# A change to a kernel

A Trainium2 kernel in raw Bass. Each change is traced through the code before it is run; then its result is given, and at the end why.

## The inputs

From the reference program:

~~~python
kernel_name = 'mk_recurrent_d1_jaxref_r8_0c49fc'
~~~

The reference program's inputs, by name, type and shape:

~~~text
L0_attn_x: float32 [2, 512, 512]
L0_attn_wq_a: float32 [192, 512]
L0_attn_q_norm_w: float32 [192]
L0_attn_wq_b: float32 [6144, 192]
L0_attn_wkv_a: float32 [128, 512]
L0_attn_kv_norm_w: float32 [64]
L0_attn_wkv_b: float32 [8192, 64]
L0_attn_wo: float32 [512, 4096]
L0_ffn_W_base: float32 [512, 512]
L0_ffn_b_base: float32 [512]
L0_ffn_W_router: float32 [8, 512]
L0_ffn_lora_A: float32 [8, 16, 512]
L0_ffn_lora_B: float32 [8, 512, 16]
~~~

## The kernel

This version passes the check below. Parts that the changes do not touch are left out, as marked.

~~~python
import concourse.bass as bass
from concourse import mybir
from contextlib import ExitStack
f32 = mybir.dt.float32
f32r = mybir.dt.float32r
f16 = mybir.dt.float16
bf16 = mybir.dt.bfloat16
u32 = mybir.dt.uint32
ALU = mybir.AluOpType
ACT = mybir.ActivationFunctionType
AX = mybir.AxisListType
P = 128
B, S, D = 2, 512, 512
NT = B * S // P
KD = D // P
NH, NOPE, ROPE, VD = 32, 128, 64, 128
QL, KL = 192, 64
NE, R = 8, 16
# ... lines 19 to 24 stand in the diff
NI = NP // GP
UPI = GP * B * HP
NU = NI * UPI
SPI = UPI * NQ
NN = NU * NQ
OPI = GP * B
NO = NI * OPI
C1 = QL + KL + ROPE + NE * R + NE
cQ, cC, cK, cH, cL = 0, QL, QL + KL, QL + KL + ROPE, QL + KL + ROPE + NE * R
PS = 1024.0
MASKED = -1e37
CONSTS = 9
wQ = 0
wR = wQ + HP * 256
wK = wR + 2 * HP * ROPE
WAF = wK + HP * KL
wV = 0
wO = wV + HP * KL
WMF = wO + HP * D
def fillers(it, s):
    pair, uu, qt = it * GP + s // 16, (s % 16) // 4, s % 4
    out = []
    if qt == 2 and UPI * it + s // 4 + 3 < NU:
        out.append(("q", UPI * it + s // 4 + 3))
    if uu == 0 and qt == 3 and pair + 1 < NP:
# ... lines 50 to 57 stand in the diff
        out.append(("M", GP * it + M_STEPS.index(s)))
    return out
OUT_STEPS = [7, 8, 11, 12, 15, 16, 17, 20]
M_STEPS = [24, 28]
SWAP = [i ^ 1 for i in range(32)]
START = [("A", 0), ("q", 0), ("q", 1), ("q", 2)]
DRAIN = [("OT", NO - 1)] + [("out", NT * (NI - 1) + t) for t in range(NT)]
RING = {}
for _item in START + [i for it in range(NI) for s in range(SPI) for i in fillers(it, s)] + DRAIN:
    RING[_item] = len(RING)
ORDER = list(RING)
DR = {_item: _n + 1 for _n, _item in enumerate(i for i in ORDER if i[0] != "q")}
RPI = sum(len(fillers(1, s)) for s in range(SPI))
DPI = RPI - UPI
def W(it, value, rate):
    return value if isinstance(it, int) else it * rate + (value - rate)
def attention_kernel(nc, x, w1, wb, lbt, wp, qw, kvw, bb, cosq, sinq, cosk, sink, identd, maskd, identbd,
                     iotad, out):
    ctx = ExitStack()
    with ctx:
        def sb(name, shape, dt=f32):
            return ctx.enter_context(nc.sbuf_tensor(name, shape, dt))
        def sem(name):
            return ctx.enter_context(nc.semaphore(name))
# ... lines 82 to 87 left out
        SQ = sb("SQ", [P, S])
        CK = sb("CK", [P, NQ, ROPE])
        SK = sb("SK", [P, NQ, ROPE])
        qwb = sb("qwb", [P, QL])
        kvwb = sb("kvwb", [P, KL])
# ... lines 93 to 95 left out
        iota = sb("iota", [P, NE])
        lbT = sb("lbT", [P, D])
        kTh, kTl = sb("kTh", [P, B * S], f32r), sb("kTl", [P, B * S], f32r)
        ch, cl = sb("ch", [P, NT, KL], f16), sb("cl", [P, NT, KL], f16)
# ... lines 100 to 104 left out
        with ExitStack() as early:
            wbh, wbl = (early.enter_context(nc.sbuf_tensor(n, [P, KD, D], f32r)) for n in ("wbh", "wbl"))
        acc = sb("acc", [P, NT, D])
        xTh, xTl = sb("xTh", [P, KD, B * S], f32r), sb("xTl", [P, KD, B * S], f32r)
        hwT = sb("hwT", [P, NT, P])
        w1raw = Wbuf[:, 0:KD * C1].rearrange("p (k c) -> p k c", k=KD)
        wbraw = Wbuf[:, KD * D:2 * KD * D].rearrange("p (k c) -> p k c", k=KD)
        QWh = [sb(f"QWh{i}", [P, 2, HP, P], f32r) for i in range(2)]
        QWl = [sb(f"QWl{i}", [P, 2, HP, P], f32r) for i in range(2)]
        q32 = [sb(f"q32_{i}", [P, S]) for i in range(2)]
        qs = [sb(f"qs{i}", [P, S]) for i in range(2)]
        Ph = [sb(f"probsTh{i}", [P, S], f16) for i in range(4)]
        Pl = [sb(f"probsTl{i}", [P, S], f16) for i in range(4)]
        nmax = sb("nmax", [P, 8])
        sums = sb("sums", [P, 4, NQ * HP])
        rinv = sb("rinv", [P, 2, NQ * HP])
        s_x = [sem(f"x{t}") for t in range(NT)]
        s_const, s_kconst, s_wbd = sem("constants_loaded"), sem("latent_constants_loaded"), sem("wb_loaded")
        s_w1d = [sem(f"w1_half{i}_loaded") for i in range(2)]
        s_wa = [sem(f"query_weights{i}_loaded") for i in range(2)]
        s_wm = [sem(f"merge_weights{i}_loaded") for i in range(2)]
# ... lines 126 to 132 stand in the diff
                                              sem("qn_doubled"), sem("kc_ready"), sem("latents_high"))
        s_ms = sem("mean_squares_ready")
        s_qk, s_qkh, s_qkl = sem("kcqn_psum"), sem("kcqn_high"), sem("kcqn_low")
        s_pool = sem("gpsimd_chain")
        s_ed, s_ex = sem("router_gap_ready"), sem("router_exp")
        s_hw, s_wt = sem("lora_hidden_ready"), sem("expert_weights_ready")
        s_sig, s_g = sem("sigmoid_ready"), sem("gate_ready")
        s_full, s_drained = sem("filler_psum"), sem("filler_drained")
        s_hi = sem("filler_high")
        s_wrh, s_wr = sem("rope_weights_high"), sem("rope_weights_split")
        s_sw = [sem(f"q_swapped{i}") for i in range(2)]
        s_qc, s_qv, s_qa, s_qh, s_ql = sem("q_copied"), sem("q_sin"), sem("q_roped"), sem("q_high"), sem("q_low")
        s_S, s_max, s_exp = sem("scores"), sem("row_max"), sem("row_exp")
        s_T, s_ph, s_pl = sem("probsT"), sem("probsT_high"), sem("probsT_low")
        s_PV, s_ri, s_o = sem("latent_out"), sem("row_sums_inverted"), sem("latent_out_normed")
        s_acc, s_acc0 = sem("acc_added"), sem("acc_zeroed")
        s_fin, s_fm, s_fx, s_xr, s_out = (sem("attn_out_final"), sem("gated"), sem("residual_added"),
                                          sem("x_reloaded"), sem("stored"))
        def unit_of(n):
            return n // NQ
        start_ctx = ExitStack()
        def st(name, shape, dt=f32):
            return start_ctx.enter_context(nc.sbuf_tensor(name, shape, dt))
        w1h, w1l = st("w1h", [P, KD, C1], f32r), st("w1l", [P, KD, C1], f32r)
        xin = [st(f"xin{i}", [P, D]) for i in range(4)]
        xn = [st(f"xn{i}", [P, D]) for i in range(2)]
# ... lines 159 to 164 stand in the diff
        ms = st("ms", [P, NT, 2])
        cf = st("cf", [P, NT, KL])
        t2 = st("t2", [P, NT, ROPE])
        top = st("top", [P, NT, 8])
        topi = st("topi", [P, NT, 8], u32)
        idx = st("idx", [P, NT, 2])
        gap = st("gap", [P, NT])
        eg = st("eg", [P, NT])
        p12 = st("p12", [P, 2, NT])
        oh = st("oh", [P, 2, NT, NE])
        kvw_s = st("kvw_s", [P, KL])
        hw = st("hw", [P, NT, NE * R])
# ... lines 177 to 180 left out
        osb = [sb(f"osb{i}", [P, NQ, P]) for i in range(2)]
# ... lines 182 to 185 left out
        out_t = out.rearrange("b (q p) d -> p (b q) d", p=P)
        xres = [Wbuf[:, t * D:(t + 1) * D] for t in range(NT)]
        @block.sync
        def _(sp):
            def load_x(t):
                if t >= 4:
                    sp.wait_ge(s_xn, t - 3)
                sp.dma_start(xin[t % 4][:, :], x_t[:, t, :]).then_inc(s_x[t], 16)
            for t in range(4):
                load_x(t)
            sp.dma_start(CK[:, :, :], cosk).then_inc(s_kconst, 16)
# ... lines 197 to 207 stand in the diff
                else:
                    sp.dma_start(WM[p % 2], wp[pair, :, WAF:WAF + WMF]).then_inc(s_wm[p % 2], 16)
            sp.wait_ge(s_w1l, 2)
            load(0, 0, 0, 0)
            for dst, src in ((CQ, cosq), (SQ, sinq), (identb, identbd), (mask, maskd), (iota, iotad), (lbT, lbt)):
                sp.dma_start(dst[:], src).then_inc(s_const, 16)
            sp.dma_start(bbb[:, :], bb.partition_broadcast(P)).then_inc(s_const, 16)
# ... lines 215 to 221 stand in the diff
            sp.wait_ge(s_wr, 1)
            load(0, 2, 2, 0)
            def swap(it, u):
                i = u % 2
                sp.wait_ge(s_qc, W(it, u + 1, UPI))
                sp.dma_start(qs[i][KL:P:2, :], q32[i][KL + 1:P:2, :]).then_inc(s_sw[i], 16)
                sp.dma_start(qs[i][KL + 1:P:2, :], q32[i][KL:P:2, :]).then_inc(s_sw[i], 16)
            def step(it, k, s):
                for kind, p in fillers(k, s):
                    if kind == "q":
                        swap(it, p)
                for kind, p in fillers(k, s - 3) if s >= 3 else ():
                    if kind in ("A", "M") and p + 2 < NP:
                        sp.wait_ge(s_drained, W(it, DR[kind, p], DPI))
                        if kind == "A":
                            sp.wait_ge(s_wr, W(it, p + 1, GP))
                        nxt = p + 2 if isinstance(it, int) else sp.snap(it * GP + (p + 2 - GP * k))
# ... lines 239 to 241 left out
            with sp.Fori(1, NI - 2) as i:
# ... lines 243 to 247 left out
            sp.wait_ge(s_drained, DR["M", NP - 1])
            sp.dma_start(Wbuf[:, :].rearrange("p (t d) -> p t d", t=NT), x_t).then_inc(s_xr, 16)
            for t in range(NT):
                sp.wait_ge(s_fx, t + 1)
                sp.dma_start(out_t[:, t, :], acc[:, t, :]).then_inc(s_out, 16)
            sp.wait_ge(s_out, 16 * NT)
        @block.tensor
        def _(pe):
            pe.wait_ge(s_id, 16)
            three = ((0, 0), (0, 1), (1, 0))
            def x_transposes(t):
                pe.wait_ge(s_xn, t + 1)
                if t >= 2:
                    pe.wait_ge(s_xl, t - 1)
                for k in range(KD):
                    mm = pe.transpose(bank[t % 2][:, k * P:(k + 1) * P], xn[t % 2][:, k * P:(k + 1) * P], ident[:, :])
                mm.then_inc(s_xt, 1)
            def project(t):
                pe.wait_ge(s_xl, t + 1)
                if t >= 2:
                    pe.wait_ge(s_prc, t - 1)
                n, tok = 0, slice(t * P, (t + 1) * P)
                for k in range(KD):
                    if t == 0 and k % 2 == 0:
                        pe.wait_ge(s_w1l, k // 2 + 1)
                    for a, b in three:
                        mm = pe.matmul(bank[2 + t % 2][:, 0:C1], (xTh, xTl)[a][:, k, tok],
                                       (w1h, w1l)[b][:, k, :], start=(n == 0), stop=(n == 3 * KD - 1))
# ... lines 276 to 286 stand in the diff
                    mm = pe.transpose(bank[4 + t % 2][:, j * P:(j + 1) * P], src, ident[:, :])
                mm.then_inc(s_qk, 1)
            def ring_slot(it, item):
                r = RING[item]
                if r >= 2:
                    kind, i = ORDER[r - 2]
                    if kind == "q":
                        pe.wait_ge(s_qc, W(it, i + 1, UPI))
                    else:
                        pe.wait_ge(s_drained, W(it, DR[kind, i], DPI))
                return rBank[r % 2]
            def absorb(it, p):
# ... lines 299 to 301 left out
                for c in range(2):
                    for h in range(HP):
                        o = (c * HP + h) * KL
                        mm = pe.matmul(dst[:, o:o + KL], w[:, wQ + h * 256 + c * P:wQ + h * 256 + (c + 1) * P],
                                       w[:, wK + h * KL:wK + (h + 1) * KL], start=True, stop=True)
                mm.then_inc(s_full, 1)
            def query(it, u):
                p, b, h = u // 4, (u // 2) % 2, u % 2
                dst = ring_slot(it, ("q", u))
                if u % 4 == 0:
                    pe.wait_ge(s_drained, W(it, DR["A", p], DPI))
                    pe.wait_ge(s_wr, W(it, p + 1, GP))
                h_, l_ = QWh[p % 2], QWl[p % 2]
                cols = slice(b * S, (b + 1) * S)
                work = ((h_, 0, R1), (h_, 0, R2), (l_, 0, R1), (h_, 1, R3), (l_, 1, R3))
                for n, (w, c, r) in enumerate(work):
                    mm = pe.matmul(dst[:, :], w[:, c, h, :], r[:, cols], start=(n == 0), stop=(n == 4))
                mm.then_inc(s_full, 1)
            def merge(it, p):
# ... lines 321 to 323 left out
                for h in range(HP):
                    mm = pe.matmul(dst[h * KL:(h + 1) * KL, :], w[:, wV + h * KL:wV + (h + 1) * KL],
                                   w[:, wO + h * D:wO + (h + 1) * D], start=True, stop=True)
                mm.then_inc(s_full, 1)
            def out_transposes(it, ob):
                dst = ring_slot(it, ("OT", ob))
                pe.wait_ge(s_o, W(it, ob + 1, OPI))
                for q in range(NQ):
# ... lines 332 to 340 left out
                    for a, b in three:
                        mm = pe.matmul(dst[:, :], (OTh, OTl)[a][:, j, t * P:(t + 1) * P], (Mh, Ml)[b][:, j, :],
                                       start=(n == 0), stop=(n == 3 * GP - 1))
                        n += 1
                mm.then_inc(s_full, 1)
            def lora_transposes(it, g):
                dst = ring_slot(it, ("HT", g))
                pe.wait_ge(s_hw, 1)
                for j in range(4):
                    mm = pe.transpose(dst[:, j * P:(j + 1) * P], hw[:, 4 * g + j, :], ident[:, :])
                mm.then_inc(s_full, 1)
# ... lines 352 to 358 stand in the diff
                    for a, b in three:
                        pe.matmul(dst[:, :], (xTh, xTl)[a][:, k, tok], (wbh, wbl)[b][:, k, :],
                                  start=(n == 0), stop=False)
                        n += 1
                pe.matmul(dst[:, :], hwT[:, t, :], lbT[:, :], start=False, stop=True).then_inc(s_full, 1)
            fill = {"HT": lora_transposes, "ffn": linear, "A": absorb, "q": query, "M": merge, "OT": out_transposes, "out": out_project}
            def scores(it, n):
                u, qt = unit_of(n), n % NQ
                b = (u // 2) % 2
                if qt == 0:
                    pe.wait_ge(s_ql, W(it, u + 1, UPI))
# ... lines 370 to 375 left out
            def transposes(it, n):
# ... lines 377 to 379 left out
                for k in range(n % NQ + 1):
                    mm = pe.transpose(tBank[n % 2][:, k * P:(k + 1) * P], Pr[n % 4][:, k * P:(k + 1) * P], ident[:, :])
                mm.then_inc(s_T, 1)
            def times_latents(it, n):
                u, qt = unit_of(n), n % NQ
# ... lines 385 to 387 left out
                    pe.wait_ge(s_o, W(it, ob - 1, OPI))
                dst = oBank[ob % 2][:, (qt * HP + h) * KL:(qt * HP + h + 1) * KL]
                m, last = 0, 3 * (qt + 1) - 1
                for k in range(qt + 1):
                    for a, c in ((Ph, ch), (Ph, cl), (Pl, ch)):
                        mm = pe.matmul(dst, a[n % 4][:, k * P:(k + 1) * P], c[:, b * NQ + k, :],
                                       start=(m == 0), stop=(m == last))
                        m += 1
                mm.then_inc(s_PV, 1)
            x_transposes(0)
            for t in range(NT):
# ... lines 399 to 412 stand in the diff
            def step(it, k, s):
                n = SPI * k + s
                transposes(it, n)
                if n + 2 < NN:
                    scores(it, n + 2)
                for kind, i in fillers(k, s):
                    fill[kind](it, i)
                if n >= 2:
                    times_latents(it, n - 2)
            pe.wait_ge(s_xl, NT)
            pe.wait_ge(s_prc, NT)
            pe.wait_ge(s_const, 16 * CONSTS)
# ... lines 425 to 427 left out
            query(0, 2)
# ... lines 429 to 439 left out
        @block.scalar
        def _(act):
            act.dma_start(ident[:, :], identd).then_inc(s_id, 16)
            for i in range(2):
                act.dma_start(w1raw[:, 2 * i:2 * i + 2, :], w1[:, 2 * i:2 * i + 2, :]).then_inc(s_w1d[i], 16)
            def high_x(t):
                act.wait_ge(s_xt, t + 1)
                act.activation(xTh[:, :, t * P:(t + 1) * P], bank[t % 2][:, :].rearrange("p (k t) -> p k t", k=KD),
                               ACT.Copy).then_inc(s_xh, 1)
            def copy_projection(t):
                act.wait_ge(s_pr, t + 1)
# ... lines 451 to 468 stand in the diff
                src = bank[4 + t % 2]
                for j, dst in enumerate((kTh, R1, R3)):
                    c = act.activation(dst[:, t * P:(t + 1) * P], src[:, j * P:(j + 1) * P], ACT.Copy)
                c.then_inc(s_qkh, 1)
            def high(it, item):
                kind, i = item
                r = RING[item]
                src = rBank[r % 2]
                if kind == "A":
                    act.wait_ge(s_full, W(it, r + 1, RPI))
                    act.activation(QWh[i % 2][:, :, :, 0:KL], src[:, 0:4 * KL].rearrange("p (c h k) -> p c h k", c=2, h=2),
                                   ACT.Copy).then_inc(s_hi, 1)
                if kind == "q":
                    act.wait_ge(s_full, W(it, r + 1, RPI))
                    if i >= 2:
                        act.wait_ge(s_ql, W(it, i - 1, UPI))
                    act.activation(q32[i % 2][:, :], src[:, :], ACT.Copy).then_inc(s_qc, 1)
# ... lines 486 to 488 left out
                if kind == "OT":
                    act.wait_ge(s_full, W(it, r + 1, RPI))
                    act.activation(OTh[:, (i // B) % GP, (i % B) * S:(i % B + 1) * S], src[:, :], ACT.Copy).then_inc(s_hi, 1)
            def high_rope_weights(it, p):
# ... lines 493 to 495 left out
                act.activation(QWh[p % 2][:, :, :, KL:P],
                               WA[p % 2][:, wR:wR + 4 * ROPE].rearrange("p (c h k) -> p c h k", c=2, h=2),
                               ACT.Copy).then_inc(s_wrh, 1)
            def high_query(it, u):
                act.wait_ge(s_qa, W(it, u + 1, UPI))
                if u >= 4:
                    act.wait_ge(s_S, W(it, NQ * (u - 3), SPI))
                act.activation(qh[u % 4][:, :], q32[u % 2][:, :], ACT.Copy).then_inc(s_qh, 1)
            def exps(it, n):
                u, qt = unit_of(n), n % NQ
                w = (qt + 1) * P
                act.wait_ge(s_max, W(it, n + 1, SPI))
                act.activation(Pr[n % 4][:, 0:w], sBank[n % 2][:, 0:w], ACT.Exp, bias=nmax[:, n % 8:n % 8 + 1],
                               scale=1.0, accum_out=sums[:, (u // 2) % 4, qt * HP + u % 2:qt * HP + u % 2 + 1])\
                   .then_inc(s_exp, 1)
            def high_probs(it, n):
                w = (n % NQ + 1) * P
                act.wait_ge(s_T, W(it, n + 1, SPI))
# ... lines 514 to 519 stand in the diff
            high_x(0)
            high_w1(1)
            for t in range(NT):
                if t + 2 < NT:
                    root(t + 2)
# ... lines 525 to 551 stand in the diff
                n = SPI * k + s
                high_probs(it, n)
                for kind, i in fillers(k, s):
                    if kind == "A":
                        high_rope_weights(it, i)
                for item in fillers(k, s - 1) if s else ():
                    if item[0] != "q":
                        high(it, item)
                if n + 2 < NN:
                    exps(it, n + 2)
                for item in fillers(k, s):
                    if item[0] == "q":
                        high(it, item)
                if s % 4 == 3 and UPI * k + s // 4 + 2 < NU:
                    high_query(it, UPI * k + s // 4 + 2)
# ... lines 567 to 573 left out
            for s in range(SPI):
                step(NI - 1, NI - 1, s)
            high(0, DRAIN[0])
            for t in range(NT):
                if t >= 4:
                    act.wait_ge(s_g, t - 3)
                act.activation(Pr[t % 4][:, :], gate[:, t, :], ACT.Sigmoid).then_inc(s_sig, 1)
        @block.gpsimd
        def _(pool):
            chain = [0]
            def link(ins):
# ... lines 585 to 590 stand in the diff
                hi, lo = QWh[p % 2][:, :, :, KL:P], QWl[p % 2][:, :, :, KL:P]
                pool.tensor_tensor(lo, raw, hi.bitcast(f32), ALU.subtract).then_inc(s_wr, 1)
            def rope(it, u):
                i = u % 2
                pool.wait_ge(s_ql, W(it, u, UPI))
                if u % 4 == 3 and u // 4 + 1 < NP:
                    pool.wait_ge(s_wr, W(it, (u + 1) // 4 + 1, GP))
# ... lines 598 to 640 stand in the diff
                        rope_weights(it, i)
                for kind, i in fillers(k, s - 1) if s else ():
                    if kind == "q":
                        rope(it, i)
            for s in range(SPI):
                step(0, 0, s)
            pool.wait_ge(s_full, RING["ffn", NT - 1] + 1)
            pool.memset(acc[:, :, :], 0.0).then_inc(s_acc0, 1)
            with pool.Fori(1, NI - 1) as i:
                for s in range(SPI):
                    step(i, 1, s)
            for s in range(SPI):
                step(NI - 1, NI - 1, s)
            for t in range(NT):
                pool.wait_ge(s_sig, t + 1)
                pool.tensor_tensor(gate[:, t, :], gate[:, t, :], Pr[t % 4][:, :], ALU.mult).then_inc(s_g, 1)
            for t in range(NT):
                if t == 0:
                    pool.wait_ge(s_xr, 16)
                pool.wait_ge(s_fm, t + 1)
                pool.tensor_tensor(acc[:, t, :], acc[:, t, :], xres[t], ALU.add).then_inc(s_fx, 1)
        @block.vector
        def _(dve):
            chain = [0]
            def link(ins):
                chain[0] += 1
                ins.then_inc(s_dv, 1)
                dve.wait_ge(s_dv, chain[0])
# ... lines 669 to 683 stand in the diff
                dve.tensor_tensor(xTl[:, :, tok], bank[t % 2][:, :].rearrange("p (k t) -> p k t", k=KD),
                                  xTh[:, :, tok].bitcast(f32), ALU.subtract).then_inc(s_xl, 1)
            def squares(t):
                dve.wait_ge(s_prc, t + 1)
                dve.tensor_tensor_reduce(qn[:, t, 0:QL], pr[:, t, cQ:cQ + QL], pr[:, t, cQ:cQ + QL], 1.0 / QL, EPS_RMS,
# ... lines 689 to 704 stand in the diff
            def low_w1(i):
# ... lines 706 to 714 stand in the diff
                c = slice(t * P, (t + 1) * P)
                dve.tensor_tensor(kTl[:, c], src[:, 0:P], kTh[:, c].bitcast(f32), ALU.subtract)
                dve.tensor_tensor(R2[:, c], src[:, P:2 * P], R1[:, c].bitcast(f32), ALU.subtract)
                dve.tensor_tensor(R3[KL:P, c], src[KL:P, 2 * P:3 * P], R3[KL:P, c].bitcast(f32), ALU.subtract)\
                   .then_inc(s_qkl, 1)
            def drain(it, item):
                kind, i = item
                r = RING[item]
                src = rBank[r % 2]
                if kind == "A":
                    dve.wait_ge(s_hi, W(it, HI[item] + 1, HPI))
                    dst = QWh[i % 2][:, :, :, 0:KL]
                    dve.tensor_tensor(QWl[i % 2][:, :, :, 0:KL], src[:, 0:4 * KL].rearrange("p (c h k) -> p c h k", c=2, h=2),
                                      dst.bitcast(f32), ALU.subtract).then_inc(s_drained, 1)
                if kind == "M":
                    dve.wait_ge(s_hi, W(it, HI[item] + 1, HPI))
                    dve.scalar_tensor_tensor(out=Ml[:, i % GP, :], in0=src[:, :], scalar=kvs[:, 0:1],
                                             in1=Mh[:, i % GP, :].bitcast(f32), op0=ALU.mult, op1=ALU.subtract)\
                       .then_inc(s_drained, 1)
                if kind == "OT":
                    dve.wait_ge(s_hi, W(it, HI[item] + 1, HPI))
                    j, c = (i // B) % GP, slice((i % B) * S, (i % B + 1) * S)
                    dve.tensor_tensor(OTl[:, j, c], src[:, :], OTh[:, j, c].bitcast(f32), ALU.subtract)\
                       .then_inc(s_drained, 1)
                if kind == "HT":
# ... lines 740 to 742 left out
                if kind == "ffn":
                    dve.wait_ge(s_full, r + 1)
                    dve.tensor_tensor(gate[:, i, :], src[:, :], bbb[:, :], ALU.add).then_inc(s_drained, 1)
                if kind == "out":
# ... lines 747 to 749 left out
                        dve.wait_ge(s_acc0, 1)
                    ins = dve.tensor_tensor(acc[:, t, :], acc[:, t, :], src[:, :], ALU.add)
                    ins.then_inc(s_drained, 1)
                    if i >= NT * (NI - 1):
                        dve.wait_ge(s_drained, DR[item])
                        dve.wait_ge(s_g, t + 1)
                        dve.tensor_tensor(acc[:, t, :], acc[:, t, :], gate[:, t, :], ALU.mult).then_inc(s_fm, 1)
            def first_rope(u):
                i, src = u % 2, rBank[RING["q", u] % 2]
                dve.wait_ge(s_full, RING["q", u] + 1)
                if u >= 2:
# ... lines 761 to 805 stand in the diff
                dve.tensor_tensor(oh[:, j, :, :], row, idx[:, :, j:j + 1].to_broadcast([P, NT, NE]), ALU.is_equal)
            dve.wait_ge(s_ex, 1)
            link(dve.tensor_scalar(p12[:, 1, :], eg[:, :], 1.0, 1.0 / LORA_SCALE, ALU.add, ALU.mult))
            link(dve.reciprocal(p12[:, 0, :], p12[:, 1, :]))
            link(dve.tensor_tensor(p12[:, 1, :], eg[:, :], p12[:, 0, :], ALU.mult))
            for j in range(2):
                ins = dve.tensor_tensor(oh[:, j, :, :], oh[:, j, :, :],
                                        p12[:, j, :].unsqueeze(2).to_broadcast([P, NT, NE]), ALU.mult)
            link(ins)
            dve.tensor_tensor(oh[:, 0, :, :], oh[:, 0, :, :], oh[:, 1, :, :], ALU.add).then_inc(s_wt, 1)
            def row_max(it, n):
                w = (n % NQ + 1) * P
# ... lines 818 to 820 left out
            def low_probs(it, n):
                w = (n % NQ + 1) * P
                dve.wait_ge(s_ph, W(it, n + 1, SPI))
                dve.scalar_tensor_tensor(out=Pl[n % 4][:, 0:w], in0=tBank[n % 2][:, 0:w], scalar=PS,
                                         in1=Ph[n % 4][:, 0:w], op0=ALU.mult, op1=ALU.subtract).then_inc(s_pl, 1)
            def normalise_block(it, ob):
                dve.wait_ge(s_PV, W(it, NQ * HP * (ob + 1), SPI))
                dve.reciprocal(rinv[:, ob % 2, :], sums[:, ob % 4, :]).then_inc(s_ri, 1)
                dve.wait_ge(s_ri, W(it, ob + 1, OPI))
                dve.tensor_tensor(osb[ob % 2][:, :, :].rearrange("p q (h c) -> p (q h) c", h=HP),
                                  oBank[ob % 2][:, :].rearrange("p (m c) -> p m c", c=KL),
                                  rinv[:, ob % 2, :].unsqueeze(2).to_broadcast([P, NQ * HP, KL]), ALU.mult)\
                   .then_inc(s_o, 1)
            def step(it, k, s):
                n = SPI * k + s
                if n + 2 < NN:
                    row_max(it, n + 2)
                for item in fillers(k, s - 1) if s else ():
                    drain(it, item)
# ... lines 840 to 848 stand in the diff
                for s in range(SPI):
                    step(i, 1, s)
            for s in range(SPI):
                step(NI - 1, NI - 1, s)
            normalise_block(0, NO - 1)
            for item in DRAIN:
                drain(0, item)
HI = {}
for _item in RING:
    if _item[0] in ("A", "M", "OT"):
        HI[_item] = len(HI)
HPI = 2 * GP + OPI
_OUTS = [((B, S, D), "float32")]
def _tables():
# ... lines 863 to 869 left out
    cosq = np.concatenate([np.ones((KL, S), np.float32), c2.T], axis=0)
    sinq = np.concatenate([np.zeros((KL, S), np.float32), s2.T], axis=0)
    cosk = (c2 * scale).reshape(NQ, P, ROPE).transpose(1, 0, 2)
    sink = (s2 * scale).reshape(NQ, P, ROPE).transpose(1, 0, 2)
    mask = np.triu(np.full((P, P), MASKED, np.float32), 1)
    return cosq, sinq, cosk, sink, np.eye(P, dtype=np.float32), mask, np.tile(np.arange(NE, dtype=np.float32), (P, 1))
def kernel(**inputs):
# ... lines 877 to 881 left out
    def by_rows(w):
        return w.reshape(KD, P, -1).transpose(1, 0, 2)
    w1 = by_rows(np.concatenate([a["wq_a"].T, a["wkv_a"].T, a["lora_A"].reshape(NE * R, D).T, a["W_router"].T], axis=1))
    wb = by_rows(a["W_base"].T)
    lbt = a["lora_B"].transpose(0, 2, 1).reshape(NE * R, D)
# ... lines 887 to 892 left out
    wkv = a["wkv_b"].reshape(NP, HP, 2, P, KL).transpose(0, 3, 2, 1, 4).reshape(NP, P, 2 * HP * KL)
# ... lines 894 to 902 left out
    for name, v in zip(names, arrays_in):
        v = np.ascontiguousarray(v)
        arrays[f"in_{name}"] = v
        args.append(nc.dram_tensor(f"in_{name}", v.shape, mybir.dt.from_np(v.dtype), kind="ExternalInput").ap())
    args.append(nc.dram_tensor("out_0", _OUTS[0][0], f32, kind="ExternalOutput").ap())
# ... lines 908 to 910 left out
~~~

## The check

Each version is built for the chip and then run in the instruction-level simulator with its race detector on. The run must end, and the outputs must be finite and agree with the reference within bounds. A version can fail by a data race, a semaphore race, a deadlock, NaN or inf, wrong values, a read of memory that it has not written, or a refusal by the build. The simulator fills memory that was never written with NaN and refuses most reads of bytes that still belong to an earlier tile.

## Change 1, to the kernel above

~~~diff
--- before.py
+++ after.py
@@ -19,6 +19,7 @@
 EPS_LN, EPS_RMS = 1e-5, 1e-6
 LORA_SCALE = 32.0 / 16.0
 NQ = S // P
+GT = 2
 HP = 2
 NP = NH // HP
 GP = 2
@@ -50,8 +51,8 @@
         out.append(("A", pair + 1))
     if s % 8 == 5 and OPI * it + s // 8 >= 1:
         out.append(("OT", OPI * it + s // 8 - 1))
-    if s in (2, 3) and it == 0:
-        out.append(("HT", s - 2))
+    if s in (4, 5) and it == 0:
+        out.append(("HT", s - 4))
     if s in OUT_STEPS:
         out.append(("out", NT * (it - 1) + OUT_STEPS.index(s)) if it else ("ffn", OUT_STEPS.index(s)))
     if s in M_STEPS:
@@ -126,7 +127,7 @@
         s_w1h, s_w1l, s_wbh, s_wbl = sem("w1_high"), sem("w1_low"), sem("wb_high"), sem("wb_low")
         s_dv, s_sq = sem("vector_chain"), sem("sqrt_done")
         s_rms = sem("rms_done")
-        s_varq = sem("variance_ready")
+        s_varq, s_rstd, s_eps = sem("variance_ready"), sem("rstd_ready"), sem("eps_set")
         s_xn, s_xt, s_xh, s_xl = sem("xn_ready"), sem("xT_psum"), sem("xT_high"), sem("xT_low")
         s_pr, s_prc = sem("proj_psum"), sem("proj_copied")
         s_id, s_cf, s_qn, s_qd, s_kc, s_ch = (sem("identity_loaded"), sem("latents_normed"), sem("qn_ready"),
@@ -159,6 +160,7 @@
         pr = st("pr", [P, NT, C1])
         qn = st("qn", [P, NT, 256])
         kc = st("kc", [P, NT, KL + ROPE])
+        eps = st("eps", [P, 1])
         stats = st("stats", [P, NT, 6])
         mv = st("mv", [P, NT, 2])
         rstd = st("rstd", [P, NT])
@@ -197,11 +199,9 @@
             sp.dma_start(SK[:, :, :], sink).then_inc(s_kconst, 16)
             sp.dma_start(qwb[:, :], qw.partition_broadcast(P)).then_inc(s_kconst, 16)
             sp.dma_start(kvwb[:, :], kvw.partition_broadcast(P)).then_inc(s_kconst, 16)
-            load_x(4)
-            load_x(5)
             sp.dma_start(wbraw, wb).then_inc(s_wbd, 16)
-            load_x(6)
-            load_x(7)
+            for t in range(4, NT):
+                load_x(t)
             def load(it, p, pair, which):
                 if which == 0:
                     sp.dma_start(WA[p % 2], wp[pair, :, 0:WAF]).then_inc(s_wa[p % 2], 16)
@@ -215,7 +215,7 @@
             for h in range(HP):
                 sp.dma_start(kvcol[h * KL:(h + 1) * KL, :], kvw.rearrange("(c a) -> c a", a=1)).then_inc(s_const, 16)
             load(0, 1, 1, 0)
-            sp.wait_ge(s_wbl, 1)
+            sp.wait_ge(s_wbl, KD)
             load(0, 0, 0, 1)
             load(0, 1, 1, 1)
             sp.wait_ge(s_drained, DR["A", 0])
@@ -276,11 +276,11 @@
                         n += 1
                 mm.then_inc(s_pr, 1)
             def key_query_transposes(t):
-                if t % NQ == 0:
-                    b = t // NQ
-                    pe.wait_ge(s_kc, b + 1)
-                    pe.wait_ge(s_qn, b + 1)
-                    pe.wait_ge(s_qd, b + 1)
+                if t % GT == 0:
+                    g = t // GT
+                    pe.wait_ge(s_kc, g + 1)
+                    pe.wait_ge(s_qn, g + 1)
+                    pe.wait_ge(s_qd, g + 1)
                 if t >= 2:
                     pe.wait_ge(s_qkl, t - 1)
                 for j, src in enumerate((kc[:, t, :], qn[:, t, 0:P], qn[:, t, P:2 * P])):
@@ -352,7 +352,7 @@
             def linear(it, t):
                 dst = ring_slot(it, ("ffn", t))
                 if t == 0:
-                    pe.wait_ge(s_wbl, 1)
+                    pe.wait_ge(s_wbl, KD)
                     pe.wait_ge(s_drained, DR["HT", 1])
                 n, tok = 0, slice(t * P, (t + 1) * P)
                 for k in range(KD):
@@ -399,14 +399,15 @@
                 if t + 1 < NT:
                     x_transposes(t + 1)
                 project(t)
-                if t == NT - 3:
+                if t == 3:
                     key_query_transposes(0)
                     key_query_transposes(1)
-                if t == NT - 2:
+                if t == 5:
                     key_query_transposes(2)
                     key_query_transposes(3)
                     absorb(0, 0)
-            query(0, 0)
+                if t == 6:
+                    query(0, 0)
             query(0, 1)
             for t in range(NQ, NT):
                 key_query_transposes(t)
@@ -451,18 +452,18 @@
                 act.activation(pr[:, t, :], bank[2 + t % 2][:, 0:C1], ACT.Copy).then_inc(s_prc, 1)
             def root(t):
                 act.wait_ge(s_varq, t + 1)
-                act.activation(rstd[:, t:t + 1], mv[:, t, 1:2], ACT.Sqrt).then_inc(s_sq, 1)
+                act.activation(rstd[:, t:t + 1], mv[:, t, 1:2], ACT.Sqrt, bias=eps[:, 0:1]).then_inc(s_sq, 1)
             def high_w1(i):
                 act.wait_ge(s_w1d[i], 16)
                 act.activation(w1h[:, 2 * i:2 * i + 2, :], w1raw[:, 2 * i:2 * i + 2, :], ACT.Copy).then_inc(s_w1h, 1)
-            def rms_roots(b):
-                act.wait_ge(s_ms, b + 1)
-                act.activation(ms[:, b * NQ:(b + 1) * NQ, :], ms[:, b * NQ:(b + 1) * NQ, :], ACT.Sqrt).then_inc(s_rms, 1)
-            def copies(b):
-                ts = slice(b * NQ, (b + 1) * NQ)
-                act.wait_ge(s_cf, b + 1)
+            def rms_roots(g):
+                act.wait_ge(s_ms, g + 1)
+                act.activation(ms[:, g * GT:(g + 1) * GT, :], ms[:, g * GT:(g + 1) * GT, :], ACT.Sqrt).then_inc(s_rms, 1)
+            def copies(g):
+                ts = slice(g * GT, (g + 1) * GT)
+                act.wait_ge(s_cf, g + 1)
                 act.activation(ch[:, ts, :], cf[:, ts, :], ACT.Copy).then_inc(s_ch, 1)
-                act.wait_ge(s_qn, b + 1)
+                act.wait_ge(s_qn, g + 1)
                 act.activation(qn[:, ts, QL:256], qn[:, ts, P:QL], ACT.Copy).then_inc(s_qd, 1)
             def high_kq(t):
                 act.wait_ge(s_qk, t + 1)
@@ -514,6 +515,9 @@
                 if n >= 4:
                     act.wait_ge(s_PV, W(it, n - 3, SPI))
                 act.activation(Ph[n % 4][:, 0:w], tBank[n % 2][:, 0:w], ACT.Copy, scale=PS).then_inc(s_ph, 1)
+            def high_wb(i):
+                act.activation(wbh[:, 2 * i:2 * i + 2, :], wbraw[:, 2 * i:2 * i + 2, :], ACT.Copy).then_inc(s_wbh, 1)
+            act.wait_ge(s_eps, 1)
             root(0)
             root(1)
             high_w1(0)
@@ -525,27 +529,26 @@
                 if t + 1 < NT:
                     high_x(t + 1)
                 copy_projection(t)
-                if t == 1:
+                if t in (0, 1):
                     act.wait_ge(s_wbd, 16)
-                    act.activation(wbh[:, :, :], wbraw, ACT.Copy).then_inc(s_wbh, 1)
-                if t == NQ - 1:
-                    rms_roots(0)
-                if t == NQ:
-                    copies(0)
-                if t == NT - 3:
-                    high_kq(0)
-                    high_kq(1)
-                if t == NT - 2:
-                    high_kq(2)
-                    high_kq(3)
+                    high_wb(t)
+                if t % 2 == 1:
+                    rms_roots(t // 2)
+                if t in (2, 4, 6):
+                    copies(t // 2 - 1)
+                if t in (3, 5):
+                    high_kq(t - 3)
+                    high_kq(t - 2)
+                if t == 5:
                     high_rope_weights(0, 0)
                     high(0, ("A", 0))
-            rms_roots(1)
-            copies(1)
+            copies(3)
             high_query(0, 0)
+            high_kq(4)
+            high_kq(5)
+            high_kq(6)
+            high_kq(7)
             high_query(0, 1)
-            for t in range(NQ, NT):
-                high_kq(t)
             act.wait_ge(s_ed, 1)
             act.activation(eg[:, :], gap[:, :], ACT.Exp).then_inc(s_ex, 1)
             def step(it, k, s):
@@ -585,6 +588,12 @@
                 chain[0] += 1
                 ins.then_inc(s_pool, 1)
                 pool.wait_ge(s_pool, chain[0])
+            def normalise(t):
+                pool.wait_ge(s_rstd, t + 1)
+                if t >= 2:
+                    pool.wait_ge(s_xt, t - 1)
+                pool.tensor_scalar(xn[t % 2][:, :], xin[t % 4][:, :], mv[:, t, 0:1], rstd[:, t:t + 1],
+                                   ALU.subtract, ALU.mult).then_inc(s_xn, 1)
             def rope_weights(it, p):
                 pool.wait_ge(s_wrh, W(it, p + 1, GP))
                 raw = WA[p % 2][:, wR:wR + 4 * ROPE].rearrange("p (c h k) -> p c h k", c=2, h=2)
@@ -598,43 +607,62 @@
                 pool.wait_ge(s_sw[i], W(it, 32 * ((u - 3) // 2 + 1), 32 * UPI // 2))
                 pool.tensor_tensor(q32[i][KL:P, :], q32[i][KL:P, :], CQ[KL:P, :], ALU.mult)
                 pool.tensor_tensor(qs[i][KL:P, :], qs[i][KL:P, :], SQ[KL:P, :], ALU.mult).then_inc(s_qv, 1)
-                pool.wait_ge(s_qv, W(it, u - 2, UPI))
+                pool.wait_ge(s_qv, W(it, u + 1, UPI))
                 pool.tensor_tensor(q32[i][KL:P, :], q32[i][KL:P, :], qs[i][KL:P, :], ALU.add).then_inc(s_qa, 1)
                 low_query(it, u)
-            def keys(b):
-                ts = slice(b * NQ, (b + 1) * NQ)
-                pool.wait_ge(s_prc, (b + 1) * NQ)
+            def keys(g):
+                ts, qs_ = slice(g * GT, (g + 1) * GT), slice(g * GT % NQ, g * GT % NQ + GT)
+                pool.wait_ge(s_prc, (g + 1) * GT)
                 xk = pr[:, ts, cK:cK + ROPE]
                 xe = xk.rearrange("p t (j a) -> p t j a", a=2)
-                se = SK[:, :, :].rearrange("p t (j a) -> p t j a", a=2)
+                se = SK[:, qs_, :].rearrange("p t (j a) -> p t j a", a=2)
                 te = t2[:, ts, :].rearrange("p t (j a) -> p t j a", a=2)
-                pool.tensor_tensor(kc[:, ts, KL:], xk, CK[:, :, :], ALU.mult)
+                pool.tensor_tensor(kc[:, ts, KL:], xk, CK[:, qs_, :], ALU.mult)
                 pool.tensor_tensor(te[:, :, :, 0], xe[:, :, :, 1], se[:, :, :, 0], ALU.mult)
                 link(pool.tensor_tensor(te[:, :, :, 1], xe[:, :, :, 0], se[:, :, :, 1], ALU.mult))
                 pool.tensor_tensor(kc[:, ts, KL:], kc[:, ts, KL:], t2[:, ts, :], ALU.add)
-                pool.wait_ge(s_cf, b + 1)
-                pool.tensor_tensor(kc[:, ts, 0:KL], cf[:, ts, :], kvw_s[:, :].unsqueeze(1).to_broadcast([P, NQ, KL]),
+                pool.wait_ge(s_cf, g + 1)
+                pool.tensor_tensor(kc[:, ts, 0:KL], cf[:, ts, :], kvw_s[:, :].unsqueeze(1).to_broadcast([P, GT, KL]),
                                    ALU.mult).then_inc(s_kc, 1)
-                pool.wait_ge(s_ch, b + 1)
+                pool.wait_ge(s_ch, g + 1)
                 link(pool.tensor_tensor(cl[:, ts, :], cf[:, ts, :], ch[:, ts, :], ALU.subtract))
             def low_query(it, u):
                 pool.wait_ge(s_qh, W(it, u + 1, UPI))
                 pool.tensor_tensor(ql[u % 4][:, :], q32[u % 2][:, :], qh[u % 4][:, :].bitcast(f32), ALU.subtract)\
                     .then_inc(s_ql, 1)
+            def finish_rope(u):
+                i = u % 2
+                if u == 2:
+                    pool.wait_ge(s_hw, 1)
+                pool.wait_ge(s_qc, u + 1)
+                pool.tensor_tensor(qs[i][KL:P, :], qs[i][KL:P, :], SQ[KL:P, :], ALU.mult).then_inc(s_qv, 1)
+                pool.wait_ge(s_qv, u + 1)
+                pool.tensor_tensor(q32[i][KL:P, :], q32[i][KL:P, :], qs[i][KL:P, :], ALU.add).then_inc(s_qa, 1)
+                low_query(0, u)
+            pool.memset(eps[:, :], EPS_LN).then_inc(s_eps, 1)
             pool.wait_ge(s_kconst, 16 * 4)
             link(pool.tensor_scalar(kvw_s[:, :], kvwb[:, :], float(NOPE + ROPE) ** -0.5, 1.0, ALU.mult, ALU.mult))
-            keys(0)
-            pool.wait_ge(s_wbh, 1)
-            pool.tensor_tensor(wbl[:, :, :], wbraw, wbh[:, :, :].bitcast(f32), ALU.subtract).then_inc(s_wbl, 1)
+            normalise(0)
+            normalise(1)
+            for t in range(NT - 1):
+                if t + 2 < NT:
+                    normalise(t + 2)
+                if t in (0, 1, 3, 5):
+                    k = (0, 1, 3, 5).index(t)
+                    pool.wait_ge(s_wbh, k // 2 + 1)
+                    pool.tensor_tensor(wbl[:, k, :], wbraw[:, k, :], wbh[:, k, :].bitcast(f32), ALU.subtract)\
+                        .then_inc(s_wbl, 1)
+                if t in (2, 4, 6):
+                    keys(t // 2 - 1)
             rope_weights(0, 0)
-            keys(1)
-            low_query(0, 0)
-            low_query(0, 1)
+            finish_rope(0)
+            keys(3)
+            finish_rope(1)
             pool.wait_ge(s_wt, 1)
             pool.tensor_tensor(hw[:, :, :].rearrange("p t (e r) -> p (t e) r", e=NE),
                                pr[:, :, cH:cH + NE * R].rearrange("p t (e r) -> p t e r", e=NE),
                                oh[:, 0, :, :].unsqueeze(3).to_broadcast([P, NT, NE, R]), ALU.mult).then_inc(s_hw, 1)
-            low_query(0, 2)
+            finish_rope(2)
             def step(it, k, s):
                 for kind, i in fillers(k, s):
                     if kind == "A":
@@ -669,15 +697,10 @@
             def variance(t):
                 dve.wait_ge(s_x[t], 16)
                 link(dve.bn_stats(stats[:, t, :], xin[t % 4][:, :]))
-                link(dve.bn_aggr(mv[:, t, :], stats[:, t, :]))
-                dve.tensor_scalar(mv[:, t, 1:2], mv[:, t, 1:2], EPS_LN, None, ALU.add).then_inc(s_varq, 1)
-            def normalise(t):
+                dve.bn_aggr(mv[:, t, :], stats[:, t, :]).then_inc(s_varq, 1)
+            def invert(t):
                 dve.wait_ge(s_sq, t + 1)
-                link(dve.reciprocal(rstd[:, t:t + 1], rstd[:, t:t + 1]))
-                if t >= 2:
-                    dve.wait_ge(s_xt, t - 1)
-                dve.tensor_scalar(xn[t % 2][:, :], xin[t % 4][:, :], mv[:, t, 0:1], rstd[:, t:t + 1],
-                                  ALU.subtract, ALU.mult).then_inc(s_xn, 1)
+                dve.reciprocal(rstd[:, t:t + 1], rstd[:, t:t + 1]).then_inc(s_rstd, 1)
             def low_x(t):
                 dve.wait_ge(s_xh, t + 1)
                 tok = slice(t * P, (t + 1) * P)
@@ -689,16 +712,16 @@
                                          ALU.mult, ALU.add, ms[:, t, 0:1])
                 ins = dve.tensor_tensor_reduce(cf[:, t, :], pr[:, t, cC:cC + KL], pr[:, t, cC:cC + KL], 1.0 / KL, EPS_RMS,
                                                ALU.mult, ALU.add, ms[:, t, 1:2])
-                if t % NQ == NQ - 1:
+                if t % GT == GT - 1:
                     ins.then_inc(s_ms, 1)
-            def latents(b):
-                ts = slice(b * NQ, (b + 1) * NQ)
-                dve.wait_ge(s_rms, b + 1)
+            def latents(g):
+                ts = slice(g * GT, (g + 1) * GT)
+                dve.wait_ge(s_rms, g + 1)
                 link(dve.reciprocal(ms[:, ts, :], ms[:, ts, :]))
-                for t in range(b * NQ, (b + 1) * NQ):
+                for t in range(g * GT, (g + 1) * GT):
                     ins = dve.tensor_scalar(cf[:, t, :], pr[:, t, cC:cC + KL], ms[:, t, 1:2], None, ALU.mult)
                 ins.then_inc(s_cf, 1)
-                for t in range(b * NQ, (b + 1) * NQ):
+                for t in range(g * GT, (g + 1) * GT):
                     ins = dve.scalar_tensor_tensor(out=qn[:, t, 0:QL], in0=pr[:, t, cQ:cQ + QL], scalar=ms[:, t, 0:1],
                                                    in1=qwb[:, :], op0=ALU.mult, op1=ALU.mult)
                 ins.then_inc(s_qn, 1)
@@ -706,9 +729,6 @@
                 dve.wait_ge(s_w1h, i + 1)
                 dve.tensor_tensor(w1l[:, 2 * i:2 * i + 2, :], w1raw[:, 2 * i:2 * i + 2, :],
                                   w1h[:, 2 * i:2 * i + 2, :].bitcast(f32), ALU.subtract).then_inc(s_w1l, 1)
-            def largest_logits(t):
-                link(dve.max(top[:, t, :], pr[:, t, cL:cL + NE]))
-                dve.max_index(topi[:, t, :], top[:, t, :], pr[:, t, cL:cL + NE])
             def low_kq(t):
                 dve.wait_ge(s_qkh, t + 1)
                 src = bank[4 + t % 2]
@@ -761,45 +781,46 @@
                     dve.wait_ge(s_ql, u - 1)
                 dve.stream_shuffle(qs[i][KL:P, :], src[KL:P, :], SWAP)
                 dve.tensor_tensor(q32[i][:, :], src[:, :], CQ[:, :], ALU.mult).then_inc(s_qc, 1)
-                dve.wait_ge(s_qc, u + 1)
-                link(dve.tensor_tensor(qs[i][KL:P, :], qs[i][KL:P, :], SQ[KL:P, :], ALU.mult))
-                dve.tensor_tensor(q32[i][KL:P, :], q32[i][KL:P, :], qs[i][KL:P, :], ALU.add).then_inc(s_qa, 1)
             variance(0)
             variance(1)
-            normalise(0)
-            normalise(1)
+            invert(0)
+            invert(1)
             low_w1(0)
             low_x(0)
             low_w1(1)
             variance(2)
             for t in range(NT):
+                if t + 2 < NT:
+                    invert(t + 2)
                 if t + 3 < NT:
                     variance(t + 3)
-                if t + 2 < NT:
-                    normalise(t + 2)
                 if t + 1 < NT:
                     low_x(t + 1)
                 if t == 0:
                     dve.wait_ge(s_kconst, 16 * 4)
-                if t == NQ:
-                    latents(0)
+                if t in (2, 4, 6):
+                    latents(t // 2 - 1)
                 squares(t)
-                largest_logits(t)
-                if t == NT - 3:
-                    low_kq(0)
-                    low_kq(1)
-                if t == NT - 2:
-                    low_kq(2)
-                    low_kq(3)
+                dve.max(top[:, t, :], pr[:, t, cL:cL + NE])
+                if t in (3, 5):
+                    low_kq(t - 3)
+                    low_kq(t - 2)
+                if t == 5:
                     drain(0, START[0])
-            latents(1)
-            dve.wait_ge(s_const, 16 * CONSTS)
+                if t == 6:
+                    dve.wait_ge(s_const, 16 * CONSTS)
+                    first_rope(0)
+            latents(3)
+            low_kq(4)
+            low_kq(5)
+            dve.tensor_tensor(gap[:, :], top[:, :, 1], top[:, :, 0], ALU.subtract).then_inc(s_ed, 1)
+            for t in range(NT):
+                ins = dve.max_index(topi[:, t, :], top[:, t, :], pr[:, t, cL:cL + NE])
+            link(ins)
+            first_rope(1)
+            low_kq(6)
+            low_kq(7)
             dve.tensor_scalar(kvs[:, :], kvcol[:, :], 1.0 / PS, None, ALU.mult)
-            first_rope(0)
-            first_rope(1)
-            for t in range(NQ, NT):
-                low_kq(t)
-            dve.tensor_tensor(gap[:, :], top[:, :, 1], top[:, :, 0], ALU.subtract).then_inc(s_ed, 1)
             link(dve.tensor_copy(idx[:, :, :], topi[:, :, 0:2]))
             row = iota[:, :].unsqueeze(1).to_broadcast([P, NT, NE])
             for j in range(2):
@@ -840,9 +861,9 @@
                 low_probs(it, n)
                 if s % 8 == 3 and n > 8:
                     normalise_block(it, OPI * k + s // 8 - 1)
-            first_rope(2)
             row_max(0, 0)
             row_max(0, 1)
+            first_rope(2)
             for s in range(SPI):
                 step(0, 0, s)
             with dve.Fori(1, NI - 1) as i:
~~~

### Trace

1. Hunks in order.
- GT = 2 is added.
- HT fillers move from s = 2,3 to s = 4,5, so RING and DR change.
- s_rstd and s_eps are added, as is tile eps [P,1].
- SP issues wb before load_x(4..7) and later waits s_wbl >= KD.
- Key/query groups become pairs (s_kc, s_qn, s_qd, s_ms, s_rms, s_cf, s_ch).
- PE moves transposes 0,1 to t=3, transposes 2,3 plus absorb to t=5, and query(0,0) to t=6.
- ACT adds the eps bias, splits wbh in two and reorders its tail.
- GpSimd takes normalise, the split wbl, keys(g) and finish_rope; rope waits s_qv at u+1.
- DVE gets invert, pairwise latents, late max_index and gap, and first_rope without its second half; first_rope(2) moves after row_max(0,1).

2. Ring. Start: A0=0, q0=1, q1=2, q2=3. Fillers now give q3=4 (s=2), A1=5 (s=3), HT0=6, HT1=7, q4=8 (s=6). DR: A0=1, A1=2, HT0=3, HT1=4. DVE drains fillers(s-1), so A1 at 4, HT0 at 5, HT1 at 6: the same order. HT0 waits q3 (s_qc 4), HT1 waits A1 (s_drained 2), q4 waits HT0 (s_drained 3, issued at DVE step 5). The totals per trip do not change, so the W() rates hold. `linear` waits DR["HT", 1] = 4 at s=7, after the drain at 6.

3. Start of the x pipeline. GpSimd sets eps, waits s_kconst 64 (four DMAs that SP issues before any x wait), then runs normalise(0), which needs s_rstd 1. That comes from variance(0) -> s_varq 1 -> root(0), which follows `act.wait_ge(s_eps, 1)` -> invert(0). The chain closes. SP's wb DMA has no wait, and load_x(4) waits s_xn 1. xin[0] is reloaded only after normalise(0), which follows bn_stats(0) through s_varq, s_sq and s_rstd. xn[t%2] is guarded by `pool.wait_ge(s_xt, t - 1)`.

4. First trips, as a cycle search. At t=0 GpSimd normalise(2) needs s_rstd 3: DVE invert(2) at t=0 needs s_sq 3, which is ACT root(2) at t=0, after high_x(0) and high_w1(1). variance(2) precedes DVE's loop. GpSimd then waits s_wbh 1, given by ACT after copy_projection(0), which needs project(0): s_xl 1 and s_w1l 2, both queued earlier on DVE. x_transposes(1), ahead of project(0), needs only normalise(1). No cycle.

5. t=2. keys(0) needs s_prc 2, s_cf 1 and s_ch 1. DVE latents(0) at t=2 waits s_rms 1, from ACT t=1 after squares(1) gave s_ms 1. DVE low_x(3) ahead of it needs x_transposes(3), hence normalise(3), which GpSimd issues at t=1. s_ch comes from copies(0) after copy_projection(2), and project(2) depends on nothing in keys(0).

6. t=3 to 5. PE transposes 0,1 wait s_kc 1, which keys(0) supplies. For t=5, transposes 2,3 wait s_kc 2 from keys(1) at GpSimd t=4; x_transposes(6) ahead of them needs normalise(6), issued before keys(1). DVE drain(A0) waits s_hi 1, from ACT t=5.

7. t=6. query(0,0) waits s_drained 1 and s_wr 1. rope_weights(0,0) stands after keys(2), which needs copies(2), after copy_projection(6); project(6) precedes the query. latents(2) on DVE needs low_x(7), and x_transposes(7) is also before the query. So s_wr arrives. R1, R2, R3 columns 0..511 come from high_kq(0..3) and low_kq(0..3), which waits s_qkh; all four low_kq are queued on DVE before drain(A0), whose increment covers them. DVE's first_rope(0) waits 9 constants; SP issues all nine before its s_wbl wait. project(7) needs low_x(7), before first_rope(0). Free.

8. Which bank is rBank[1]? The map is left out. Use of rBank[0] by absorb inside the loop, plus banks 0-5 for x, projections and kq, fits rBank = 6,7, but the printed lines do not show it.

9. wb. GpSimd k=0..3 at t=0,1,3,5 waits s_wbh 1,1,2,2; ACT gives 2 in total. s_wbl reaches 4 = KD, so `sp.wait_ge(s_wbl, KD)` covers every reader of wbraw before the WM loads. acc, over wbh/wbl, is still cleared after the last ffn matmul.

10. Tail. GpSimd finish_rope(0) waits s_qc 1, gives s_qa 1, then low_query waits s_qh 1. ACT high_query(0,0) follows copies(3), which needs latents(3) only, not keys(3). Next keys(3) gives s_kc 4 for transposes 6,7. DVE low_kq(4),(5) need ACT high_kq(4),(5), after high_query(0,0). first_rope(1) follows, then low_kq(6),(7); ACT high_query(0,1) after high_kq(7) needs s_qa 2, from finish_rope(1), already possible. s_ed comes before that. No loop of waits.

11. s_qv. finish_rope gives 1,2,3; rope(3) increments to 4 and waits u+1 = 4; the rate is still UPI. The products feeding each add are therefore complete. SQ reaches GpSimd through DVE's s_const wait and s_qc. first_rope(2) reuses slot 0 after s_ql 1 (u-1), which follows GpSimd's last read.

12. s_qc has two incrementing engines: DVE for q0..q2, ACT from q3. With first_rope(2) now after row_max(0,1), could q3's increment precede q2's? ACT step 2 runs exps(0,4), waiting s_max 5, before high(q3). row_max(0,4) is queued on DVE after first_rope(2), so the two are ordered. query(0,2) needs only s_qc 1, and scores 0,1 need s_ql 1 (q0), so row_max first does not block.

13. Unlinked `dve.max`: are gap and max_index reading stale top? latents(3) has `link(dve.reciprocal(...))` after max(7), a DVE completion wait beyond all eight. `link(ins)` covers topi before the idx copy. bn_aggr to mv is read only after s_varq.

14. keys slices: g*GT%NQ gives 0,2,0,2, right for CK and SK. Shapes [P,2,64] agree. cl tiles 0-3 precede finish_rope(0)'s s_ql 1, and tiles 4-7 precede s_ql 3. GpSimd operands are all SBUF; first_rope's q PSUM reads stay on DVE.

15. Overlays of start tiles (w1h, xin, pr, hw). qh[0] is written after s_qa 1, hence after normalise(7), and on ACT after copy_projection(7), hence after projection 7. HT reads hw two steps later; osb, OT, gate and M writes come at steps 8 and later, while some Pr writes were already unordered against those reads. finish_rope(2) waits s_hw before anything that leads to qh[2] or ql[2]. No overlap is shown to break. Whether qh[2], written at step 3, lies over hw's first half is not printed, but qh would have to reach at least past about 54 KiB.

16. Weighing: every count and wait chain closes. The riskiest new access is GpSimd finishing DVE's rope in q32/qs, closed by `pool.wait_ge(s_qc, u + 1)` together with s_ql. What remains is the unseen overlay and bank map. The forecast is a pass.

Verdict before the run: it passes the check (chance of passing: 82 in 100).

### Result

The version passed the check.

## Why change 1 passed

A near version failed with a data race:

~~~text
RaceCondition: Serialization hazard (Pool instruction with Q7 core 4 reading SBUF partitions 64-79 then Pool instruction with Q7 core 0 reading SBUF partitions 64-79): the earlier instruction is Pool instruction #51 and engine Pool is only synchronized with Pool instructions through #49 when the current instruction issues; two Q7 cores both reading, or both writing, the same 16 SBUF partitions at the same time can corrupt data and hang the Pool engine (seen on trn2 hardware). Make the Pool engine wait for the earlier instruction's completion before it issues the current one.
Earlier instruction:
[cut]
~~~

From that version to this one:

~~~diff
--- before.py
+++ after.py
@@ -633,4 +633,6 @@
             def finish_rope(u):
                 i = u % 2
+                if u == 2:
+                    pool.wait_ge(s_hw, 1)
                 pool.wait_ge(s_qc, u + 1)
                 pool.tensor_tensor(qs[i][KL:P, :], qs[i][KL:P, :], SQ[KL:P, :], ALU.mult).then_inc(s_qv, 1)
~~~

The tightest place is Pool's move from `hw` to `finish_rope(2)`. The `hw` product runs on partitions 0-127 from start 0, so Q7 core 4 reads 64-79. The next Pool tensor op, `pool.tensor_tensor(qs[i][KL:P, :], ...)`, starts at KL = 64, so core 0 reads 64-79.

The message states the rule: two cores must not both read, or both write, the same 16 partitions without a completion wait. It fits the code: without the added lines only `pool.wait_ge(s_qc, u + 1)` stands between, and `first_rope(2)` waits for `query(0,2)` and s_ql 1, neither of which implies `hw` is done. Pool instruction #51 is likely the `hw` product. The added `pool.wait_ge(s_hw, 1)` waits for exactly its `.then_inc(s_hw, 1)`.

The other entries are covered. For u = 0, s_qc 1 needs `query(0,0)`, which waits s_wr 1 from `rope_weights(0, 0)`. For u = 1, `keys(3)` ends in a `link`. Inside, s_qv orders product and add, and s_qh follows s_qa before the full-height `low_query`. `rope` waits s_ql, and s_wr after new rope weights.

On a chip. No chip run of this version is shown, and a pass in the simulator leaves that open.

The trace in hindsight. The forecast was right. No step tested the rule that mattered: which Q7 core serves a partition when the start moves from 0 to 64. Step 15 noticed "finish_rope(2) waits s_hw", but used it only for a tile overlay. Step 16 named `finish_rope` as the riskiest access and closed it with s_qc and s_ql. For u = 2 those order the data in q32 and qs, not the `hw` read; s_hw does. That closure is incomplete. The counts in steps 2 to 14 recount correctly. Step 8 (banks) and step 15 (overlays, with an underived "about 54 KiB") rested on left-out lines; the pass settles both for the checker.

To carry over. When Pool gains work on a partition slice such as `[KL:P]`, check each neighbouring Pool instruction with another start partition for a wait on its completion, even when the two share no data.
